# A change to a kernel

A Trainium2 kernel in raw Bass. Each change is traced through the code before it is run; then its result is given, and at the end why.

## The inputs

The reference program's inputs, by name, type and shape:

~~~text
x: float32 [8, 128, 128]
ctx_1024: float32 [8, 128, 128]
L0_attn_wq: float32 [1024, 128]
L0_attn_wk: float32 [1024, 128]
L0_attn_wv: float32 [1024, 128]
L0_attn_wo: float32 [128, 1024]
L0_xattn_Wq: float32 [128, 128]
L0_xattn_bq: float32 [128]
L0_xattn_Wk: float32 [128, 128]
L0_xattn_bk: float32 [128]
L0_xattn_Wv: float32 [128, 128]
L0_xattn_bv: float32 [128]
L0_ffn_Wg: float32 [128, 8]
L0_ffn_bg: float32 [8]
L0_ffn_We: float32 [128, 128]
L0_ffn_be: float32 [128]
L1_attn_W_attn: float32 [128, 384]
L1_attn_b_attn: float32 [384]
L1_attn_W_proj: float32 [128, 128]
L1_attn_b_proj: float32 [128]
L1_xattn_Wq: float32 [128, 128]
L1_xattn_Wk: float32 [128, 128]
L1_xattn_Wv: float32 [128, 128]
L1_ffn_w_gate: float32 [512, 128]
L1_ffn_w_up: float32 [512, 128]
L1_ffn_w_down: float32 [128, 512]
~~~

## The kernel

This version passes the check below. Parts that the changes do not touch are left out, as marked.

~~~python
from contextlib import ExitStack
import concourse.bass as bass
from concourse import mybir
ALU = mybir.AluOpType
ACT = mybir.ActivationFunctionType
F32 = mybir.dt.float32
F32R = mybir.dt.float32r
F16 = mybir.dt.float16
BF16 = mybir.dt.bfloat16
I32 = mybir.dt.int32
AX_X = mybir.AxisListType.X
P = 128
NB = 8
NTOK = NB * P
H = 16
DH0 = 64
G = 8
DH1 = 8
INNER = 512
NE = 8
NPAIR = NB // 2
TP = 2 * P
HP = 2 * H
QP = HP // 4
VW = 96
# ... lines 26 to 35 stand in the diff
TICKS0 = NQ + 3
T1 = NQ
GAP = 2
SCALE0 = DH0 ** -0.5
SCALE1 = DH1 ** -0.5
# ... lines 41 to 44 left out
NW = INNER * P
def decoder(nc, x_tok, x_T, ctx_T, wq0, wk0, wv0, wo0, xwq0, xbq0, xwk0, xbk0, xwv0, xbv0,
            wge, bge, wqk1, bqk1, wv1, bv1, wp1, bp1, xwq1, xwq1s, xwk1, xwk1s, xwv1,
            wgu, wdn, rot, decay, out):
    v_piece = nc.dram_tensor("v_piece", [NB, H, P, DH0], F32, kind="Internal").ap()
    k_piece = [nc.dram_tensor(f"k_piece{g}", [2, P, N[g] * P], F16, kind="Internal").ap() for g in MIDS]
    q_piece = [nc.dram_tensor(f"q_piece{g}", [3, P, N[g] * P], F16, kind="Internal").ap() for g in MIDS]
    with ExitStack() as ctx:
        def sb(name, shape, dt=F32):
            return ctx.enter_context(nc.sbuf_tensor(name, shape, dt))
        def sem(name):
            return ctx.enter_context(nc.semaphore(name))
        PS = ctx.enter_context(nc.psum_tensor("PS", [P, 8, 512], F32))
        xt = sb("xt", [P, NB, P])
        xT = sb("xT", [P, NTOK])
        cT = sb("cT", [P, NTOK])
# ... lines 61 to 68 left out
        V = sb("V", [P, 2, HP, VW])
        PT = sb("PT", [P, SLOTS_PT, 512])
        On = sb("On", [P, HP, DH0])
        OT = sb("OT", [P, 2, G, P])
        En = sb("En", [P, H, P], F16)
        rowmax = sb("rowmax", [P, P])
        MR = sb("MR", [P, 2, P], F16)
        ident = sb("ident", [P, P])
        ident_b = sb("ident_b", [P, P], BF16)
        maskq = sb("maskq", [P, P], BF16)
        maskk = sb("maskk", [P, P], BF16)
        res = sb("res", [P, NB, P])
# ... lines 81 to 97 left out
        wx1 = sb("wx1", [P, 5, P])
        rot_s = sb("rot_s", [P, 4, P])
        decay_s = sb("decay_s", [P, P])
        wgu_s = sb("wgu_s", [P, 2 * INNER])
        wdn_s = sb("wdn_s", [P, INNER])
# ... lines 103 to 109 stand in the diff
            return arena[:, i * n:(i + 1) * n]
        def flat(x):
            return x.rearrange("p a b -> p (a b)")
        KA = [part(0), part(3)]
        KB = [part(1), part(4)]
        QS = [part(2), part(5)]
        w0f, Vf, af = flat(w0[:]), V[:].rearrange("p a n c -> p (a n c)"), arena[:].bitcast(F32)
        ab = arena[:].bitcast(BF16)
        tB = w0f[:, 0:NTOK]
        mA, mC, kx0, vx0 = (w0f[:, NTOK + i * 512:NTOK + (i + 1) * 512] for i in range(4))
        stacks = [arena[:, 0:12288], arena[:, 12288:24576], Vf[:, 0:4096].bitcast(F16)]
        Kst, Qst = ([st.rearrange("p (i n t) -> p i n t", i=2, n=H)[:, i] for st in stacks] for i in range(2))
        VE = [af[:, 12288 + B0[g] * H * 32:12288 + (B0[g] + N[g]) * H * 32]
              for g in MIDS]
        o1 = Vf[:, 4096:5120].rearrange("p (i c) -> p i c", i=2)
# ... lines 125 to 148 stand in the diff
            return buf[:, n * P:(n + 1) * P]
        def by_column(buf, i):
            v = buf.rearrange("p (n a g t) -> p a g n t", a=2, g=G, t=8)
            return v[:, :, 2 * (i % 4):2 * (i % 4) + 2, :, :]
        def bank(i):
            return PS[:, i, :]
        named = {}
        def s(name):
            if name not in named:
                named[name] = sem(name)
# ... lines 159 to 165 stand in the diff
            banks = PJ[t % QP]
            return ((t // QP + 1, banks[k]),) if t < NQ - QP and k < len(banks) else ()
        def quad_bank(Q):
            return 3 if Q in (1, 3) else 2
        def z_max(b):
            return 4 * b - 3 if b else 0
        def z_out(o):
            return 4 * (o // 2) + 2 + o % 2 - (o // 2 == NB - 1)
# ... lines 174 to 187 stand in the diff
            F = 12 + 2 * N[g]
            steps = {"mid": (0, 2, 3, 4, 5, 6, 7, 8, 9, 11, 12, 13, 14, 15, 17, 18, 19, 20, 21),
                     "late": (0, 2, 3, 4, 6, 7, 9, 10, 11, *range(12, F + 1), F + 1, F + 3)}[kind]
            roots = {"mid": (0, 9, 15), "late": (0, 7, F + 1)}[kind]
            for i in steps:
                if kind == "late" and i == 12:
                    t, k = max((t, k), ffn_from)
                TICKS.setdefault((t, places[k]), []).append((kind, g, i))
                skip = 1 + (WAITS[kind] if i in roots and g in (0, 1, 3) else 0)
                if t >= TICKS0:
                    skip += SLACK[kind].get(i, 0)
                t, k = t + (k + skip) // len(places), (k + skip) % len(places)
                if i == F:
                    FFN_END[g] = t, k
            return t, k
        WAITS = {"mid": 2, "late": 3}
        SLACK = {"mid": {}, "late": {2: 1, 9: 1, 10: 3, 12: 2, 14: 2, 16: 2, 18: 2, 21: 14}}
        at = plan("mid", 0, 4 * LAST[0] + 6, 1, (0, 2))
# ... lines 206 to 212 stand in the diff
            for uses, at in ((q_use, 0), (k_use, 5)):
                for b in range(NB):
                    if 0 <= u - at - u1(b) < 4:
                        uses[b, u - at - u1(b)] = len(q_use) + len(k_use)
# ... lines 217 to 227 left out
        def _(sp):
            sp.dma_start(xT[:], x_T).then_inc(s("ld_x"), 16)
# ... lines 230 to 234 left out
            sp.dma_start(xt[:], x_tok).then_inc(s("ld_wo"), 16)
            sp.dma_start(cT[:], ctx_T).then_inc(s("ld_ctx"), 16)
            for dst, src in ((wx0[:, 0, :], xwq0), (wx0[:, 1, :], xwk0), (wx0[:, 2, :], xwv0),
# ... lines 238 to 241 left out
                sp.dma_start(dst, src).then_inc(s("ld_ctx"), 16)
            sp.dma_start(wgu_s[:], wgu).then_inc(s("ld_late"), 16)
            sp.dma_start(wdn_s[:], wdn).then_inc(s("ld_late"), 16)
            for dst, src in ((bvx0[:], xbv0.partition_broadcast(P)), (wge_s[:], wge),
# ... lines 246 to 249 left out
                sp.dma_start(dst, src).then_inc(s("ld_mid"), 16)
# ... lines 251 to 268 left out
            for h in MIDS:
                cols = slice(B0[h] * P, (B0[h] + N[h]) * P)
# ... lines 271 to 278 left out
                for r in range(2):
                    sp.dma_start(rows(Kst[h], r), k_piece[h].rearrange("i (d n) t -> (i d) (n t)", d=DH1))\
                        .then_inc(s(f"stack_in{h}"), 16)
                sp.wait_ge(s("q_out"), 48 * (h + 1))
                for r in range(2):
# ... lines 284 to 290 stand in the diff
        def tok(x, n=4):
            return x[:, 0:n * P].rearrange("p (b d) -> p b d", b=n)
        def tokens(x, g):
            return x[:, B0[g] * P:(B0[g] + N[g]) * P]
        def batches(x, g):
            return x[:, B0[g]:B0[g] + N[g]]
        def part_of(x, g):
            return x[:, 0:N[g] * P]
        @block.gpsimd
        def _(pool):
            step = [0]
            ts, tt = nc.gpsimd.tensor_scalar, nc.gpsimd.tensor_tensor
            def link(ins):
                step[0] += 1
                ins.then_inc(s("pool_step"), 1)
                pool.wait_ge(s("pool_step"), step[0])
# ... lines 307 to 346 left out
            def ternary(n):
                src, dst = ((wgu_s[:, 0:INNER], wgu_i[:, 0:INNER]),
# ... lines 349 to 351 left out
                ts(dst, src, MAGIC, None, ALU.subtract).then_inc(s("w_int"), 1)
# ... lines 353 to 379 left out
            def late(g, i):
# ... lines 381 to 393 left out
        def _(pe):
            mm, turn = nc.tensor.matmul, nc.tensor.transpose
            def tiles(g, dst, lhsT, rhs, shared=False):
                for b in range(N[g]):
                    c = slice(b * P, (b + 1) * P)
                    m = mm(dst[:, c], lhsT[:, c], rhs if shared else rhs[:, c], start=True, stop=True)
                return m
            def project(p, i):
                w, slot = i // 4, i % 2
                at = projected_at(p, i)
                if p == 0:
                    pe.wait_ge(s("hi"), 2 + i // 2 if i < 8 else 7)
# ... lines 406 to 410 left out
                if i >= 8:
# ... lines 412 to 415 left out
                    mm(bank(at), xh[:, x], w0h[:, 2, cols], start=False, stop=True).then_inc(s("proj_done"), 1)
                    return
                for gi in range(2):
                    g = slice((2 * (i % 4) + gi) * P, (2 * (i % 4) + gi + 1) * P)
                    dst = bank(at)[:, gi * TP:(gi + 1) * TP]
# ... lines 421 to 425 left out
            def scores_q(Q):
# ... lines 427 to 430 left out
                if Q >= 2:
                    pe.wait_ge(s("max_done"), Q if Q > AHEAD - 1 else Q - 1)
                for h in range(4):
                    n, dst = 4 * q + h, bank(quad_bank(Q))[:, h * P:(h + 1) * P]
# ... lines 435 to 437 left out
            def scores_k(Q):
                p, q, b = Q // QP, Q % QP, Q // 4
                if Q:
                    pe.wait_ge(s("exp_done"), Q)
# ... lines 442 to 444 left out
                for h in range(4):
                    n, dst = 4 * q + h, bank(3)[:, h * P:(h + 1) * P]
# ... lines 447 to 450 left out
            def weigh(Q):
                p, q = Q // QP, Q % QP
                pe.wait_ge(s("exp_done"), Q + 1)
                pe.wait_ge(*v_there(p, q))
                if Q:
                    pe.wait_ge(s("norm_done"), Q)
                else:
                    pe.wait_ge(s("v_ones"), 1)
                for j in range(2):
                    for a in range(2):
                        for h in range(2):
                            first, n = (2 * j + a) * VW, 2 * j + h
# ... lines 463 to 466 left out
            def turn_max(b):
# ... lines 468 to 473 left out
                turn(bank(5)[0:H, 0:P], rowmax[:, b * H:(b + 1) * H], ident[:]).then_inc(s("turn_done"), 1)
            def turn_out(o):
                pe.wait_ge(s("turn_free"), z_out(o))
                pe.wait_ge(s("norm_done"), 2 * o + 2)
                for r in range(4):
                    n = 8 * (o % 4) + 2 * r
                    m = turn(bank(5)[:, r * P:(r + 1) * P], On[:, n:n + 2, :], ident[:])
                m.then_inc(s("turn_done"), 1)
            def project_out(b):
# ... lines 483 to 485 left out
                for g in range(G):
                    m = mm(bank(5)[:, 0:P], OT[:, b % 2, g, :], wo[:, g, :], start=(g == 0), stop=(g == G - 1))
                m.then_inc(s("turn_done"), 1)
            def project_next(t, k):
                for p, i in next_projection(t, k):
                    project(p, i)
# ... lines 492 to 498 stand in the diff
                if i == 0:
                    if g == 0:
# ... lines 501 to 503 left out
                        pe.wait_ge(s("ve_done"), g)
                    mm(part_of(bank(6), g), wx0[:, 1, :], tokens(cT, g), start=True, stop=True).then_inc(s("pe_kx0"), 1)
# ... lines 506 to 512 stand in the diff
                    mm(part_of(bank(7), g), wx0[:, 0, :], tokens(xT, g), start=True, stop=True).then_inc(s("pe_q0"), 1)
                if i == 5:
                    pe.wait_ge(s("q0"), g + 1)
                    tiles(g, part_of(bank(6), g), part_of(mA, g), part_of(kx0, g)).then_inc(s("pe_s0"), 1)
                if i == 7:
                    pe.wait_ge(s("exp0"), g + 1)
                    for b in range(N[g]):
                        m = turn(part_of(bank(7), g)[:, b * P:(b + 1) * P], mC[:, b * P:(b + 1) * P], ident[:])
                    m.then_inc(s("pe_p0"), 1)
                if i == 8:
# ... lines 523 to 529 stand in the diff
                        pe.wait_ge(s("ld_mid"), 160)
                    for b in range(N[g]):
                        m = mm(bank(6 + b // 2)[:, (b % 2) * 256:(b % 2) * 256 + P + NE],
# ... lines 533 to 539 stand in the diff
                if i == 20:
                    mm(part_of(bank(6), g), w1[:, 0, :], tokens(xT, g), start=True, stop=True).then_inc(s("pe_q1a"), 1)
                if i == 21:
# ... lines 543 to 550 stand in the diff
                pe.wait_ge(s(f"stack_in{g}"), 64)
# ... lines 552 to 558 stand in the diff
                    n, part_ = 4 * q + h, dst[:, h * P:(h + 1) * P]
                    if of_keys:
                        mm(part_, K[:, n, t], Q[:, n, t], start=False, stop=False)
                        m = mm(part_, En[:, n, :], MR[:, b % 2, :], start=False, stop=(h == 3))
                    else:
                        m = mm(part_, Q[:, n, t], K[:, n, t], start=False, stop=(h == 3))
# ... lines 565 to 571 stand in the diff
                        pe.wait_ge(s("o1_out"), b)
                for r in range(4):
                    g = GROUP[b]
                    n = (b - B0[g]) * H + 4 * q + r
                    m = mm(bank(3)[32 * r:32 * r + 32, q * P:(q + 1) * P], VE[g][:, 32 * n:32 * n + 32],
                           PT[:, v % SLOTS_PT, r * P:(r + 1) * P], start=True, stop=True)
                m.then_inc(s("pv1_done"), 1)
            def scores(u):
                for b in range(NB):
                    if 0 <= u - u1(b) < 4:
# ... lines 582 to 588 stand in the diff
                                pe.wait_ge(s(read), outs)
                        if b:
                            pe.wait_ge(s("mr1_done"), b)
                        turn(bank(4)[0:H, 0:P], rowmax[:, b * H:(b + 1) * H], ident[:])\
                            .then_inc(s("pe_mt1"), 1)
                for b in range(NB):
                    if 5 <= u - u1(b) < 9:
                        scores1(k_use[b, u - u1(b) - 5], b, u - u1(b) - 5, True)
            def outputs(u):
                for b in range(NB):
                    if 6 <= u - u1(b) < 10:
                        weigh1(b, u - u1(b) - 6)
                for b in range(NB):
                    steps = out_step(b, u)
                    if steps:
                        pe.wait_ge(s("mr1_done"), len([c for c in range(NB) if u1(c) + 4 <= u]))
                    if 0 in steps:
                        pe.wait_ge(s("o1_out"), b + 1)
                        if b:
                            pe.wait_ge(s("res1_done"), b)
                        for q in range(4):
                            m = turn(bank(4)[:, q * P:(q + 1) * P], o1[:, b % 2, q * P:(q + 1) * P], ident[:])
                        m.then_inc(s("pe_ot1"), 1)
                    if 1 in steps:
                        pe.wait_ge(s("on1_done"), b + 1)
                        turn(bank(4)[:, 0:P], On1, ident[:]).then_inc(s("pe_on1"), 1)
                    if 2 in steps:
                        pe.wait_ge(s("onT1_done"), b + 1)
                        mm(bank(4)[:, P:2 * P], OnT1, wp1_s[:], start=True, stop=True).then_inc(s("pe_y1"), 1)
            def late(g, i):
                if i == 0:
                    if g == LATES[0]:
                        pe.wait_ge(s("turn_free"), 8 * NPAIR)
# ... lines 622 to 657 stand in the diff
                            pe.wait_ge(s("h_done"), before[-1] + 1)
                        for k in range(2):
                            m = mm(bank(gate_bank(b) + k), x5T[g][:, (b - B0[g]) * P:(b - B0[g] + 1) * P],
                                   wgu_i[:, k * INNER:(k + 1) * INNER], start=True, stop=True)
                        m.then_inc(s("pe_gu"), 1)
# ... lines 663 to 679 stand in the diff
                for kind, g, i in TICKS.get((t, k), ()):
                    (mid if kind == "mid" else late)(g, i)
# ... lines 682 to 684 left out
            for Q in range(AHEAD):
                scores_q(Q)
# ... lines 687 to 722 left out
        def _(act):
            fn = nc.scalar.activation
            act.wait_ge(s("ld_x"), 16)
            fn(xh[:], xT[:], ACT.Copy).then_inc(s("hi"), 1)
            for w in range(3):
                for j in range(2):
                    act.wait_ge(s(("ld_wk", "ld_wq", "ld_wv")[w] + str(j)), 16)
                    cols = slice(512 * j, 512 * j + 512)
                    fn(w0h[:, w, cols], w0[:, w, cols], ACT.Copy).then_inc(s("hi"), 1)
            def empty_projection(p, i):
                at = projected_at(p, i)
                src = bank(at).rearrange("p (g n t) -> p g n t", g=2, t=8)
                act.wait_ge(s("proj_done"), NPROJ * p + i + 1)
                if i < 8:
                    if p >= 2:
                        act.wait_ge(s("sk_done"), QP * (p - 1))
                    dst = by_column((KA, QS)[i // 4][p % 2][0:64, :], i)
# ... lines 740 to 742 left out
                else:
# ... lines 744 to 746 left out
                    fn(v_half(h)[:, (i % 2) * 512:(i % 2) * 512 + 512], bank(at), ACT.Copy)\
                        .then_inc(s("vn_in") if p == 0 else pj_free[i % 2], 1)
            def exp0(Q):
                act.wait_ge(s("sk_done"), Q + 1)
                if Q >= SLOTS_PT:
                    act.wait_ge(s("pv_done"), Q - SLOTS_PT + 1)
                fn(PT[:, Q % SLOTS_PT, :], bank(3), ACT.Exp, scale=SCALE0).then_inc(s("exp_done"), 1)
            def empty_next(t, k):
                for p, i in next_projection(t, k):
# ... lines 756 to 767 stand in the diff
                    fn(part_of(kx0, g), part_of(bank(6), g), ACT.Identity, bias=bx0[:, 1:2]).then_inc(s("kx0"), 1)
                    act.wait_ge(s("pe_vx0"), g + 1)
                    fn(part_of(vx0, g), part_of(bank(7), g), ACT.Copy).then_inc(s("vx0"), 1)
# ... lines 771 to 777 stand in the diff
                if i == 6:
                    act.wait_ge(s("sub0"), g + 1)
                    fn(part_of(mC, g), part_of(mC, g), ACT.Exp, scale=SCALEX).then_inc(s("exp0"), 1)
                if i == 7:
                    act.wait_ge(s("pe_p0"), g + 1)
                    fn(part_of(mA, g), part_of(bank(7), g), ACT.Copy).then_inc(s("p0T"), 1)
# ... lines 784 to 797 stand in the diff
                        act.wait_ge(s("v_out0"), 16 * NPAIR)
                        act.wait_ge(s("v_out1"), 16 * NPAIR)
                    fn(tokens(kph, g), part_of(bank(7), g), ACT.Identity, bias=b1[:, 1:2]).then_inc(s("kp_hi"), 1)
                if i == 20:
                    act.wait_ge(s("pe_q1a"), g + 1)
                    fn(tokens(qph, g), part_of(bank(6), g), ACT.Identity, bias=b1[:, 0:1]).then_inc(s("qp_hi"), 1)
            def scores(u):
                for b in range(NB):
                    if 5 <= u - u1(b) < 9:
                        q = u - u1(b) - 5
                        v, w = 4 * b + q, k_use[b, q]
# ... lines 809 to 816 stand in the diff
                        act.wait_ge(s("pe_on1"), b + 1)
                        fn(OnT1, bank(4)[:, 0:P], ACT.Copy).then_inc(s("onT1_done"), 1)
                    if u - u1(b) == 9:
                        act.wait_ge(s("pv1_done"), 4 * b + 4)
                        if b >= 2:
                            act.wait_ge(s("pe_ot1"), b - 1)
                        fn(o1[:, b % 2, :], bank(3), ACT.Copy).then_inc(s("o1_out"), 1)
# ... lines 824 to 839 stand in the diff
                        act.wait_ge(s("gu_scale"), g - 2)
                    for b in gates_at(g, j):
# ... lines 842 to 844 left out
                        fn(th[g][:, b % 2, :], bank(gate_bank(b)), ACT.Silu if g == LATES[-1] else ACT.Tanh,
                           scale=sm8[:, 4, b:b + 1])\
                            .then_inc(s("tanh"), 1)
                    if j:
                        b = B0[g] + j - 1
# ... lines 850 to 856 stand in the diff
                    fn(hb[g][:, b % 2, :], hb[g][:, b % 2, :], ACT.Copy, bias=MAGIC,
                       scale=hs[:, 2 * (g - 3) + b % 2, 2:3]).then_inc(s("h_round"), 1)
                if i == 15 + 2 * N[g]:
                    normalise(g, 2)
            def run(t, k):
                for kind, g, i in TICKS.get((t, k), ()):
                    (mid if kind == "mid" else late)(g, i)
# ... lines 864 to 884 left out
        def _(dve):
            step = [0]
            V_ = nc.vector
            tt, ts, stt = V_.tensor_tensor, V_.tensor_scalar, V_.scalar_tensor_tensor
            def link(ins):
                step[0] += 1
                ins.then_inc(s("dve_step"), 1)
                dve.wait_ge(s("dve_step"), step[0])
            def over(x, n, width):
                return x.unsqueeze(1).broadcast_to([P, n, width])
            def across(x, n, width):
                return x.unsqueeze(2).broadcast_to([P, n, width])
            dve.wait_ge(s("hi"), 1)
            tt(xl[:], xT[:], xh[:].bitcast(F32), ALU.subtract).then_inc(s("lo"), 1)
            for w in range(3):
                for j in range(2):
                    cols = slice(512 * j, 512 * j + 512)
                    dve.wait_ge(s("hi"), 2 * w + j + 2)
# ... lines 903 to 911 left out
            def maxima(Q):
                dve.wait_ge(s("sq_done"), Q + 1)
                V_.reduce_max(rowmax[:, 4 * Q:4 * Q + 4], tok(bank(quad_bank(Q))), AX_X)\
                    .then_inc(s("max_done"), 1)
            def negated_maxima(event, count, src, b, done):
                dve.wait_ge(s(event), count)
                link(ts(MR[0:H, b % 2, :], src[0:H, 0:P], -1.0, None, ALU.mult))
                stt(MR[32:32 + H, b % 2, :], src[0:H, 0:P], -1.0, MR[0:H, b % 2, :],
                    ALU.mult, ALU.subtract).then_inc(s(done), 1)
# ... lines 921 to 926 left out
            def normalize(Q):
                n = 4 * (Q % QP)
                o = bank(4)[:, 0:4 * VW].rearrange("p (n d) -> p n d", n=4)
                dve.wait_ge(s("pv_done"), Q + 1)
                if Q >= QP:
                    dve.wait_ge(s("turn_done"), z_out((Q - QP) // 2) + 1)
# ... lines 933 to 935 left out
            def place_out(o):
# ... lines 937 to 939 left out
                dst = OT[:, b % 2, :, :].rearrange("p g (m t) -> p m g t", t=8)
                if b >= 2 and o % 2 == 0:
                    dve.wait_ge(s("turn_done"), z_y(b - 2) + 1)
                V_.tensor_copy(dst[:, 8 * (o % 2):8 * (o % 2) + 8], src).then_inc(s("turn_free"), 1)
            def add_out(b):
# ... lines 945 to 947 left out
                tt(res[:, b, :], bank(5)[:, 0:P], xt[:, b, :], ALU.add).then_inc(s("turn_free"), 1)
# ... lines 949 to 952 left out
            def moments(g, k, *last):
                if last:
                    dve.wait_ge(*last)
                for b in range(B0[g], B0[g] + N[g]):
                    m = V_.bn_stats(stats[:, b, :], res[:, b, :])
                link(m)
                for b in range(B0[g], B0[g] + N[g]):
# ... lines 960 to 969 stand in the diff
                    moments(g, 0, s("turn_free"), z_y(LAST[g]) + 1)
                if i == 5:
                    dve.wait_ge(s("pe_s0"), g + 1)
                    link(V_.reduce_max(sm8[:, 0, hb4], tok(part_of(bank(6), g), N[g]), AX_X))
                    tt(tok(part_of(mC, g), N[g]), tok(part_of(bank(6), g), N[g]), across(sm8[:, 0, hb4], N[g], P), ALU.subtract).then_inc(s("sub0"), 1)
                if i == 7:
                    dve.wait_ge(s("exp0"), g + 1)
                    link(V_.reduce_sum(sm8[:, 1, hb4], tok(part_of(mC, g), N[g]), AX_X))
                    link(V_.reciprocal(sm8[:, 2, hb4], sm8[:, 1, hb4]))
                if i == 8:
                    dve.wait_ge(s("x1b"), g + 1)
                    dve.wait_ge(s("pe_o0"), g + 1)
                    for j in range(N[g]):
                        b = B0[g] + j
# ... lines 984 to 988 left out
                if i == 13:
# ... lines 990 to 996 left out
                    tt(l4, l4, across(sm8[:, 0, hb4], N[g], NE), ALU.subtract).then_inc(s("gate_sub"), 1)
# ... lines 998 to 1012 left out
                if i == 20:
                    dve.wait_ge(s("qp_hi"), g + 1)
                    stt(tokens(qpl, g), part_of(bank(6), g), b1[:, 0:1], tokens(qph, g), ALU.add, ALU.subtract)\
                        .then_inc(s("qp_lo"), 1)
                if i == 21:
                    dve.wait_ge(s("ve_ones"), 1)
                    dve.wait_ge(s("pe_v1a"), g + 1)
                    tt(VE[g].rearrange("p (b n c) -> p b n c", b=N[g], n=H)[:, :, :, 0:DH1],
                       part_of(bank(7), g).rearrange("p (b n c) -> p b n c", b=N[g], n=H),
                       bv1_s[:].rearrange("p (n c) -> p n c", n=H).unsqueeze(1).broadcast_to([P, N[g], H, DH1]),
                       ALU.add).then_inc(s("ve_done"), 1)
            def scores(u):
                for b in range(NB):
                    if 0 <= u - u1(b) < 4:
# ... lines 1027 to 1034 stand in the diff
                        negated_maxima("pe_mt1", b + 1, bank(4), b, "mr1_done")
            def outputs(u):
                for b in range(NB):
                    if 0 in out_step(b, u):
                        o = bank(4).rearrange("p (n c) -> p n c", n=H)
                        dve.wait_ge(s("pe_ot1"), b + 1)
                        link(V_.reciprocal(rec[:, b % 2, :], o[:, :, DH1]))
                        if b:
                            dve.wait_ge(s("pe_on1"), b)
                        tt(On1.rearrange("p (n c) -> p n c", n=H), o[:, :, 0:DH1],
                           across(rec[:, b % 2, :], H, DH1), ALU.mult).then_inc(s("on1_done"), 1)
                    if 2 in out_step(b, u):
                        dve.wait_ge(s("x3b"), GROUP[b] + 1)
                        dve.wait_ge(s("pe_y1"), b + 1)
# ... lines 1049 to 1055 stand in the diff
                if g != LATES[-1]:
                    link(stt(h, silu, 1.0, bank(gate_bank(b)), ALU.add, ALU.mult))
                    silu = h
                stt(h, bank(gate_bank(b) + 1), sm8[:, 5, b:b + 1], silu, ALU.mult, ALU.mult)\
                    .then_inc(s("h_done"), 1)
                dve.wait_ge(s("h_done"), b + 1)
                link(V_.tensor_reduce(sc[:, 0:1], h, AX_X, ALU.max, apply_absolute_value=True))
# ... lines 1063 to 1069 stand in the diff
                    dve.wait_ge(s("pe_hT"), b - 1)
                ts(hi[g][:, b % 2, :], h, MAGIC + 127.0, MAGIC, ALU.min, ALU.subtract).then_inc(s("h_int"), 1)
# ... lines 1072 to 1100 stand in the diff
                        dve.wait_ge(*normalised(g, 1, j))
                    link(V_.tensor_reduce(sm8[:, 0, hb4], batches(xt, g), AX_X, ALU.max,
                                          apply_absolute_value=True))
                    link(ts(sm8[:, 1, hb4], sm8[:, 0, hb4], 1e-5, 1.0 / 127.0, ALU.max, ALU.mult))
                    link(V_.reciprocal(sm8[:, 2, hb4], sm8[:, 1, hb4]))
                    for j in range(N[g]):
                        b = B0[g] + j
                        m = ts(x5r[g][:, j * P:(j + 1) * P], xt[:, b, :], sm8[:, 2, b:b + 1], MAGIC,
                               ALU.mult, ALU.add)
                    link(m)
                    ts(part_of(x5q[g], g), part_of(x5r[g], g), MAGIC + 127.0, MAGIC, ALU.min, ALU.subtract).then_inc(s("x5q"), 1)
                    last = g == LATES[-1]
                    link(ts(sm8[:, 4, hb4], sm8[:, 1, hb4], wscl[:, 0:1], 1.0 if last else 0.5, ALU.mult, ALU.mult))
# ... lines 1114 to 1138 left out
            for t in range(TICKS0):
# ... lines 1140 to 1150 left out
                if t == 2:
                    dve.wait_ge(s("pe_wsum"), 1)
                    link(ts(wscl[:, 0:3], bank(6)[:, 0:3], 1.0 / NW, 1e-5, ALU.mult, ALU.max))
                    V_.reciprocal(wscl[:, 4:7], wscl[:, 0:3]).then_inc(s("w_scale"), 1)
# ... lines 1155 to 1175 left out
def kernel(**inputs):
# ... lines 1177 to 1187 left out
    scale = base[None, :] ** (pos / f32(512.0))[:, None]
# ... lines 1189 to 1196 left out
    ahead = pos[None, :] - pos[:, None]
# ... lines 1198 to 1226 left out
~~~

## The check

Each version is built for the chip and then run in the instruction-level simulator with its race detector on. The run must end, and the outputs must be finite and agree with the reference within bounds. A version can fail by a data race, a semaphore race, a deadlock, NaN or inf, wrong values, a read of memory that it has not written, or a refusal by the build. The simulator fills memory that was never written with NaN and refuses most reads of bytes that still belong to an earlier tile.

## Change 1, to the kernel above

~~~diff
--- before.py
+++ after.py
@@ -26,10 +26,10 @@
 VN_COLS = DH0 + 4
 NPROJ = 12
 SLOTS_PT = 3
-N = (3, 3, 2, 4, 4)
-B0 = (0, 3, 6, 0, 4)
+N = (3, 3, 2, 4, 2, 2)
+B0 = (0, 3, 6, 0, 4, 6)
 LAST = tuple(b + n - 1 for b, n in zip(B0, N))
-MIDS, LATES = (0, 1, 2), (3, 4)
+MIDS, LATES = (0, 1, 2), (3, 4, 5)
 GROUP = tuple(g for g in MIDS for _ in range(N[g]))
 NQ = NPAIR * QP
 AHEAD = 5
@@ -103,7 +103,7 @@
         wabs = sb("wabs", [P, 4])
         wscl = sb("wscl", [P, 8])
         ones = sb("ones", [P, P])
-        hs = sb("hs", [P, 4, 4])
+        hs = sb("hs", [P, 6, 4])
         sm8 = sb("sm8", [P, 8, NB])
         lgt = sb("lgt", [P, NB, NE])
         def part(i, n=4096):
@@ -125,24 +125,32 @@
         On1, OnT1 = Vf[:, 5120:5120 + P], Vf[:, 5120 + P:5120 + 2 * P]
         VNh = VN[:].bitcast(F16)
         kph, kpl, qph, qpl = (VNh[:, i * NTOK:(i + 1) * NTOK] for i in range(4))
-        def two(first, offset, n, where=af):
-            return dict(zip(LATES, (where[:, x + first:x + first + n] for x in (0, offset))))
-        def ring(both):
-            return {g: x.rearrange("p (i c) -> p i c", i=2) for g, x in both.items()}
-        lA, lC, lD, lE = (dict(zip(LATES, (x, Vf[:, i * 512:(i + 1) * 512])))
+        Onf, OTf = flat(On[:]), OT[:].rearrange("p b g c -> p (b g c)")
+        Onb, wgub = Onf.bitcast(BF16), wgu_s[:].bitcast(BF16)
+        def three(first, offset, n, own, where=af):
+            return {3: where[:, first:first + n], 4: own, 5: where[:, offset + first:offset + first + n]}
+        def ring(sets):
+            return {g: x.rearrange("p (i c) -> p i c", i=2) for g, x in sets.items()}
+        lA, lC, lD, lE = ({3: x, 4: Onf[:, i * TP:(i + 1) * TP], 5: Vf[:, i * 512:(i + 1) * 512]}
                           for i, x in enumerate((mA, mC, kx0, vx0)))
-        kx1, vx1, x5r = (two(i * 512, 6144, 512) for i in range(3))
-        hb, th = (ring(two(1536 + i * 1024, 6144, 1024)) for i in range(2))
-        x5q, x5T = (two(7168 + i * 512, 12288, 512, ab) for i in range(2))
-        hi, hT = (ring(two(8192 + i * 1024, 12288, 1024, ab)) for i in range(2))
-        LBANKS = {3: (5, 6, 7), 4: (4, 0, 1)}
+        kx1, vx1, x5r = (three(i * 512, 6144, 512, Onf[:, (4 + i) * TP:(5 + i) * TP]) for i in range(3))
+        hb, th = (ring(three(1536 + i * 1024, 6144, 1024, OTf[:, i * 1024:(i + 1) * 1024])) for i in range(2))
+        x5q, x5T = (three(7168 + i * 512, 12288, 512, Onb[:, 14 * TP + i * TP:14 * TP + (i + 1) * TP], ab)
+                    for i in range(2))
+        hi, hT = (ring(three(8192 + i * 1024, 12288, 1024, wgub[:, i * 1024:(i + 1) * 1024], ab))
+                  for i in range(2))
+        LTILES = {3: (PS[:, 5, :], PS[:, 6, :], PS[:, 7, :]),
+                  4: (PS[:, 5, TP:2 * TP], PS[:, 2, 0:TP], PS[:, 2, TP:2 * TP]),
+                  5: (PS[:, 4, 0:TP], PS[:, 3, 0:TP], PS[:, 3, TP:2 * TP])}
+        def late_of(b):
+            return LATES[(b >= B0[4]) + (b >= B0[5])]
         def gate_bank(b):
-            return 6 if b < B0[-1] else 2 * (b % 2)
+            return 0 if b in (4, 6) else 6
         def gates_at(g, j):
-            ahead = int(g == LATES[-1])
+            ahead = int(g != LATES[0])
             return [B0[g] + k for k in (range(ahead + 1) if j == 0 else (j + ahead,)) if k < N[g]]
-        def down_bank(b):
-            return LBANKS[LATES[b >= B0[-1]]][0]
+        def down_tile(b):
+            return LTILES[late_of(b)][0]
         wob = flat(wo[:]).bitcast(BF16)
         wgu_i, wdn_i = wob[:, 0:2 * INNER], wob[:, 2 * INNER:3 * INNER]
         def head(buf, n):
@@ -159,7 +167,7 @@
             return named[name]
         qk_in = [sem("qk_in0"), sem("qk_in1")]
         pj_free = [sem("pj_free0"), sem("pj_free1")]
-        s1_free = [sem(f"s1_free{i}") for i in range(3)]
+        s1_free = [sem(f"s1_free{i}") for i in range(2)]
         block = ctx.enter_context(nc.Block())
         PJ = ((0, 1, 2), (3, 4, 5), (6, 7), (8,), (9,), (10,), (11,), ())
         def next_projection(t, k):
@@ -174,14 +182,14 @@
         def z_y(b):
             return 4 * b + 4 - (b == NB - 1)
         def u1(b):
-            return 4 * b + (GAP if b >= B0[-1] else 0)
+            return 4 * b + (GAP if b >= B0[LATES[1]] else 0)
         def out_step(b, u):
             i = u - u1(b) - 10
             return (0, 1, 2) if i == 0 and b == NB - 1 else (i,) if 0 <= i <= 2 and b < NB - 1 else ()
         def normalised(g, k, j):
             if g != LATES[-1]:
                 return s(f"xn{g}"), N[g] * k + j + 1
-            return (s("xn4"), 2 * k + j + 1) if j < 2 else (s("xn4_dve"), 2 * k + j - 1)
+            return (s("xn5"), k + 1) if j == 0 else (s("xn5_dve"), k + 1)
         FFN_END = {}
         TICKS = {}
         def plan(kind, g, t, k, places, ffn_from=(0, 0)):
@@ -206,7 +214,9 @@
         at = plan("mid", 1, *max((at[0] + 1, 0), (4 * LAST[1] + 7, 0)), (0, 1, 2))
         at = plan("mid", 2, *max((at[0] + 1, 0), (4 * LAST[2] + 7, 0)), (1,))
         at = plan("late", 3, *max(at, (T1 + u1(LAST[3]) + 13, 0)), (0, 1))
-        at = max(at, plan("late", 4, T1 + u1(LAST[4]) + 11, 0, (0, 1), FFN_END[3]))
+        after1 = T1 + u1(NB - 1) + 11, 0
+        at = max(at, plan("late", 4, T1 + u1(LAST[4]) + 13, 0, (0, 1), max(FFN_END[3], after1)))
+        at = max(at, plan("late", 5, *after1, (0, 1), FFN_END[4]))
         TICKS1 = at[0] + 1 - T1
         q_use, k_use = {}, {}
         for u in range(TICKS1):
@@ -284,7 +294,7 @@
                     sp.dma_start(rows(Qst[h], r), q_piece[h][r:r + 2].rearrange("i (d n) t -> (i d) (n t)", d=DH1))\
                         .then_inc(s(f"stack_in{h}"), 16)
             for b in range(NB):
-                g = LATES[b >= B0[-1]]
+                g = late_of(b)
                 sp.wait_ge(*normalised(g, 2, b - B0[g]))
                 sp.dma_start(out[b], xt[:, b, :]).then_inc(s("out_sem"), 16)
             sp.wait_ge(s("out_sem"), 16 * NB)
@@ -492,7 +502,7 @@
             def turn_x(g, k, at):
                 for b in range(N[g]):
                     pe.wait_ge(*normalised(g, k, b))
-                    m = turn(bank(at)[:, b * P:(b + 1) * P], xt[:, B0[g] + b, :], ident[:])
+                    m = turn(at[:, b * P:(b + 1) * P], xt[:, B0[g] + b, :], ident[:])
                 m.then_inc(s(f"pe_x{g}"), 1)
                 return
             def mid(g, i):
@@ -506,7 +516,7 @@
                     tiles(g, part_of(bank(7), g), tokens(cT, g), wx0[:, 2, :], True).then_inc(s("pe_vx0"), 1)
                 if i == 3:
                     pe.wait_ge(s("kx0"), g + 1)
-                    turn_x(g, 0, 6)
+                    turn_x(g, 0, bank(6))
                 if i == 4:
                     pe.wait_ge(s("vx0"), g + 1)
                     pe.wait_ge(s(f"xT{g}"), 1)
@@ -523,7 +533,7 @@
                     pe.wait_ge(s("p0T"), g + 1)
                     tiles(g, part_of(bank(6), g), part_of(mA, g), part_of(vx0, g)).then_inc(s("pe_o0"), 1)
                 if i == 12:
-                    turn_x(g, 1, 7)
+                    turn_x(g, 1, bank(7))
                 if i == 13:
                     pe.wait_ge(s(f"xT{g}"), 2)
                     if g == 0:
@@ -533,7 +543,7 @@
                                tokens(xT, g)[:, b * P:(b + 1) * P], wge_s[:], start=True, stop=True)
                     m.then_inc(s("pe_ffn"), 1)
                 if i == 18:
-                    turn_x(g, 2, 6)
+                    turn_x(g, 2, bank(6))
                 if i == 19:
                     pe.wait_ge(s(f"xT{g}"), 3)
                     mm(part_of(bank(7), g), w1[:, 1, :], tokens(xT, g), start=True, stop=True).then_inc(s("pe_k1a"), 1)
@@ -543,8 +553,8 @@
                     pe.wait_ge(s("kp_lo"), g + 1)
                     tiles(g, part_of(bank(7), g), tokens(xT, g), w1[:, 2, :], True).then_inc(s("pe_v1a"), 1)
             def scores1(w, b, q, of_keys):
-                if w >= 3:
-                    pe.wait_ge(s1_free[w % 3], w // 3)
+                if w >= 2:
+                    pe.wait_ge(s1_free[w % 2], w // 2)
                 else:
                     pe.wait_ge(s("max_done"), NQ)
                 g = GROUP[b]
@@ -552,7 +562,7 @@
                 if of_keys:
                     pe.wait_ge(s("mr1_done"), b + 1)
                 t = slice((b - B0[g]) * P, (b - B0[g] + 1) * P)
-                K, Q, dst = Kst[g], Qst[g], bank(w % 3)
+                K, Q, dst = Kst[g], Qst[g], bank(w % 2)
                 mm(dst, ident_b[:], (maskk if of_keys else maskq)[:].unsqueeze(1).broadcast_to([P, 4, P]),
                    start=True, stop=False)
                 for h in range(4):
@@ -565,7 +575,7 @@
                 m.then_inc(s("scores1_done"), 1)
             def weigh1(b, q):
                 v, w = 4 * b + q, k_use[b, q]
-                pe.wait_ge(s1_free[w % 3], w // 3 + 1)
+                pe.wait_ge(s1_free[w % 2], w // 2 + 1)
                 if q == 0:
                     pe.wait_ge(s("ve_done"), GROUP[b] + 1)
                     if b:
@@ -582,7 +592,7 @@
                         scores1(q_use[b, u - u1(b)], b, u - u1(b), False)
                     if u - u1(b) == 4:
                         w = q_use[b, 3]
-                        pe.wait_ge(s1_free[w % 3], w // 3 + 1)
+                        pe.wait_ge(s1_free[w % 2], w // 2 + 1)
                         for at, read in ((10, "on1_done"), (11, "onT1_done"), (12, "res1_done")):
                             outs = len([c for c in range(NB) if u1(c) + at < u])
                             if outs:
@@ -622,36 +632,38 @@
                         pe.wait_ge(s("qp_lo"), 3)
                         pe.wait_ge(s("ve_done"), 3)
                     else:
-                        pe.wait_ge(s("res1_done"), NB)
-                    mm(part_of(bank(LBANKS[g][1]), g), wx1[:, 2, :], tokens(cT, g), start=True, stop=True)
-                    mm(part_of(bank(LBANKS[g][2]), g), wx1[:, 3, :], tokens(cT, g), start=True, stop=True).then_inc(s("pe_k1"), 1)
-                    tiles(g, part_of(bank(LBANKS[g][0]), g), tokens(cT, g), wx1[:, 4, :], True).then_inc(s("pe_vx1"), 1)
+                        pe.wait_ge(s("res1_done"), B0[g] + N[g])
+                    mm(part_of(LTILES[g][1], g), wx1[:, 2, :], tokens(cT, g), start=True, stop=True)
+                    mm(part_of(LTILES[g][2], g), wx1[:, 3, :], tokens(cT, g), start=True, stop=True).then_inc(s("pe_k1"), 1)
+                    tiles(g, part_of(LTILES[g][0], g), tokens(cT, g), wx1[:, 4, :], True).then_inc(s("pe_vx1"), 1)
                 if i == 3:
                     pe.wait_ge(s("vx1"), g - 2)
-                    turn_x(g, 0, LBANKS[g][0])
+                    turn_x(g, 0, LTILES[g][0])
                 if i == 4:
                     pe.wait_ge(s("k1_mul"), g - 2)
                     pe.wait_ge(s(f"xT{g}"), 1)
-                    mm(part_of(bank(LBANKS[g][1]), g), wx1[:, 0, :], tokens(xT, g), start=True, stop=True)
-                    mm(part_of(bank(LBANKS[g][2]), g), wx1[:, 1, :], tokens(xT, g), start=True, stop=True).then_inc(s("pe_q"), 1)
+                    mm(part_of(LTILES[g][1], g), wx1[:, 0, :], tokens(xT, g), start=True, stop=True)
+                    mm(part_of(LTILES[g][2], g), wx1[:, 1, :], tokens(xT, g), start=True, stop=True).then_inc(s("pe_q"), 1)
                 if i == 6:
                     pe.wait_ge(s("k1_rot"), g - 2)
                     pe.wait_ge(s("q_rot"), g - 2)
-                    tiles(g, part_of(bank(LBANKS[g][0]), g), part_of(kx1[g], g), part_of(lA[g], g)).then_inc(s("pe_sx1"), 1)
+                    tiles(g, part_of(LTILES[g][0], g), part_of(kx1[g], g), part_of(lA[g], g)).then_inc(s("pe_sx1"), 1)
                 if i == 7:
                     pe.wait_ge(s("sx1"), g - 2)
-                    tiles(g, part_of(bank(LBANKS[g][1]), g), part_of(lD[g], g), part_of(vx1[g], g)).then_inc(s("pe_ox1"), 1)
+                    tiles(g, part_of(LTILES[g][1], g), part_of(lD[g], g), part_of(vx1[g], g)).then_inc(s("pe_ox1"), 1)
                 if i == 11:
                     pe.wait_ge(s("x5q"), g - 2)
                     for b in range(N[g]):
                         c = slice(b * P, (b + 1) * P)
-                        m = turn(bank(LBANKS[g][0]).bitcast(BF16)[:, c], x5q[g][:, c], ident_b[:])
+                        m = turn(LTILES[g][0].bitcast(BF16)[:, c], x5q[g][:, c], ident_b[:])
                     m.then_inc(s("pe_x5T"), 1)
                 if 12 <= i <= 12 + 2 * N[g] and i % 2 == 0:
                     j = i // 2 - 6
                     if j == 0:
                         pe.wait_ge(s("x5T"), g - 2)
                         pe.wait_ge(s("w_int"), 3)
+                    if g == LATES[1] and j == 0:
+                        pe.wait_ge(s("res1_done"), NB)
                     for b in gates_at(g, j):
                         before = [c for c in range(b) if gate_bank(c) == gate_bank(b)]
                         if before:
@@ -663,17 +675,17 @@
                     if j:
                         down(B0[g] + j - 1)
             def down(b):
-                g = LATES[b >= B0[-1]]
+                g = late_of(b)
                 pe.wait_ge(s("h_int"), b + 1)
                 if b:
                     pe.wait_ge(s("res_f1"), b)
                 for c in range(4):
-                    m = turn(bank(down_bank(b)).bitcast(BF16)[:, c * P:(c + 1) * P],
+                    m = turn(down_tile(b).bitcast(BF16)[:, c * P:(c + 1) * P],
                              hi[g][:, b % 2, c * P:(c + 1) * P], ident_b[:])
                 m.then_inc(s("pe_hT"), 1)
                 pe.wait_ge(s("hT"), b + 1)
                 for c in range(4):
-                    m = mm(bank(down_bank(b))[:, 0:P], hT[g][:, b % 2, c * P:(c + 1) * P],
+                    m = mm(down_tile(b)[:, 0:P], hT[g][:, b % 2, c * P:(c + 1) * P],
                            wdn_i[:, c * P:(c + 1) * P], start=(c == 0), stop=(c == 3))
                 m.then_inc(s("pe_down"), 1)
             def run(t, k):
@@ -756,12 +768,12 @@
                     empty_projection(p, i)
             def normalise(g, k):
                 act.wait_ge(s(f"rstd{g}"), k + 1)
-                for b in range(B0[g], B0[g] + (2 if g == LATES[-1] else N[g])):
+                for b in range(B0[g], B0[g] + (1 if g == LATES[-1] else N[g])):
                     fn(xt[:, b, :], res[:, b, :], ACT.Identity, bias=shift[:, b:b + 1],
                        scale=rstd[:, b:b + 1]).then_inc(s(f"xn{g}"), 1)
             def copy_x(g, k, at):
                 act.wait_ge(s(f"pe_x{g}"), k + 1)
-                fn(tokens(xT, g), part_of(bank(at), g), ACT.Copy).then_inc(s(f"xT{g}"), 1)
+                fn(tokens(xT, g), part_of(at, g), ACT.Copy).then_inc(s(f"xT{g}"), 1)
             def mid(g, i):
                 if i == 0:
                     act.wait_ge(s("pe_kx0"), g + 1)
@@ -771,7 +783,7 @@
                 if i == 2:
                     normalise(g, 0)
                 if i == 3:
-                    copy_x(g, 0, 6)
+                    copy_x(g, 0, bank(6))
                 if i == 4:
                     act.wait_ge(s("pe_q0"), g + 1)
                     fn(part_of(mA, g), part_of(bank(7), g), ACT.Identity, bias=bx0[:, 0:1]).then_inc(s("q0"), 1)
@@ -784,14 +796,14 @@
                 if i == 11:
                     normalise(g, 1)
                 if i == 12:
-                    copy_x(g, 1, 7)
+                    copy_x(g, 1, bank(7))
                 if i == 14:
                     act.wait_ge(s("gate_sub"), g + 1)
                     fn(batches(lgt, g), batches(lgt, g), ACT.Exp).then_inc(s("gate_exp"), 1)
                 if i == 17:
                     normalise(g, 2)
                 if i == 18:
-                    copy_x(g, 2, 6)
+                    copy_x(g, 2, bank(6))
                 if i == 19:
                     act.wait_ge(s("pe_k1a"), g + 1)
                     if g == 0:
@@ -809,8 +821,8 @@
                         act.wait_ge(s("scores1_done"), w + 1)
                         if v >= SLOTS_PT:
                             act.wait_ge(s("pv1_done"), v - SLOTS_PT + 1)
-                        fn(PT[:, v % SLOTS_PT, :], bank(w % 3), ACT.Exp, scale=SCALE1)\
-                            .then_inc(s1_free[w % 3], 1)
+                        fn(PT[:, v % SLOTS_PT, :], bank(w % 2), ACT.Exp, scale=SCALE1)\
+                            .then_inc(s1_free[w % 2], 1)
             def outputs(u):
                 for b in range(NB):
                     if 1 in out_step(b, u):
@@ -824,16 +836,16 @@
             def late(g, i):
                 if i == 0:
                     act.wait_ge(s("pe_vx1"), g - 2)
-                    fn(part_of(vx1[g], g), part_of(bank(LBANKS[g][0]), g), ACT.Copy).then_inc(s("vx1"), 1)
+                    fn(part_of(vx1[g], g), part_of(LTILES[g][0], g), ACT.Copy).then_inc(s("vx1"), 1)
                 if i == 2:
                     normalise(g, 0)
                 if i == 3:
-                    copy_x(g, 0, LBANKS[g][0])
+                    copy_x(g, 0, LTILES[g][0])
                 if i == 9:
                     normalise(g, 1)
                 if i == 11:
                     act.wait_ge(s("pe_x5T"), g - 2)
-                    fn(part_of(x5T[g], g), bank(LBANKS[g][0]).bitcast(BF16)[:, 0:N[g] * P], ACT.Copy).then_inc(s("x5T"), 1)
+                    fn(part_of(x5T[g], g), LTILES[g][0].bitcast(BF16)[:, 0:N[g] * P], ACT.Copy).then_inc(s("x5T"), 1)
                 if 12 <= i <= 12 + 2 * N[g] and i % 2 == 0:
                     j = i // 2 - 6
                     if j == 0:
@@ -850,7 +862,7 @@
                         act.wait_ge(s("pe_hT"), b + 1)
                         if b >= 2:
                             act.wait_ge(s("pe_down"), b - 1)
-                        fn(hT[g][:, b % 2, :], bank(LBANKS[g][0]).bitcast(BF16)[:, 0:INNER], ACT.Copy).then_inc(s("hT"), 1)
+                        fn(hT[g][:, b % 2, :], LTILES[g][0].bitcast(BF16)[:, 0:INNER], ACT.Copy).then_inc(s("hT"), 1)
                 if 13 <= i < 12 + 2 * N[g] and i % 2:
                     b = B0[g] + (i - 13) // 2
                     act.wait_ge(s("h_scale"), b + 1)
@@ -960,10 +972,10 @@
                     m = V_.bn_aggr(mv[:, b, :], stats[:, b, :])
                 m.then_inc(s(f"moments{g}"), 1)
                 if g == LATES[-1]:
-                    dve.wait_ge(s("rstd4"), k + 1)
-                    for b in range(B0[g] + 2, B0[g] + 4):
+                    dve.wait_ge(s("rstd5"), k + 1)
+                    for b in range(B0[g] + 1, B0[g] + N[g]):
                         ts(xt[:, b, :], res[:, b, :], mv[:, b, 0:1], rstd[:, b:b + 1], ALU.subtract, ALU.mult)\
-                            .then_inc(s("xn4_dve"), 1)
+                            .then_inc(s("xn5_dve"), 1)
             def mid(g, i):
                 hb4 = slice(B0[g], B0[g] + N[g])
                 if i == 0:
@@ -1027,8 +1039,8 @@
                         q = u - u1(b)
                         w = q_use[b, q]
                         dve.wait_ge(s("scores1_done"), w + 1)
-                        V_.reduce_max(rowmax[:, b * H + 4 * q:b * H + 4 * q + 4], tok(bank(w % 3)), AX_X)\
-                            .then_inc(s1_free[w % 3], 1)
+                        V_.reduce_max(rowmax[:, b * H + 4 * q:b * H + 4 * q + 4], tok(bank(w % 2)), AX_X)\
+                            .then_inc(s1_free[w % 2], 1)
                     if u - u1(b) == 4:
                         if b >= 2:
                             dve.wait_ge(s("scores1_done"), k_use[b - 2, 3] + 1)
@@ -1049,7 +1061,7 @@
                         tt(res[:, b, :], bank(4)[:, P:2 * P], tB[:, b * P:(b + 1) * P], ALU.add)\
                             .then_inc(s("res1_done"), 1)
             def hidden_product(b):
-                g = LATES[b >= B0[-1]]
+                g = late_of(b)
                 h, sc = hb[g][:, b % 2, :], hs[:, 2 * (g - 3) + b % 2, :]
                 dve.wait_ge(s("tanh"), b + 1)
                 silu = th[g][:, b % 2, :]
@@ -1063,7 +1075,7 @@
                 link(ts(sc[:, 1:2], sc[:, 0:1], 1e-5, 1.0 / 127.0, ALU.max, ALU.mult))
                 V_.reciprocal(sc[:, 2:3], sc[:, 1:2]).then_inc(s("h_scale"), 1)
             def hidden_whole(b):
-                g = LATES[b >= B0[-1]]
+                g = late_of(b)
                 h, sc = hb[g][:, b % 2, :], hs[:, 2 * (g - 3) + b % 2, :]
                 dve.wait_ge(s("h_round"), b + 1)
                 if b >= 2:
@@ -1072,29 +1084,29 @@
                 link(ts(sm8[:, 6, b:b + 1], sc[:, 1:2], wscl[:, 2:3], None, ALU.mult))
             def add_down(b):
                 dve.wait_ge(s("pe_down"), b + 1)
-                stt(res[:, b, :], bank(down_bank(b))[:, 0:P], sm8[:, 6, b:b + 1], xt[:, b, :],
+                stt(res[:, b, :], down_tile(b)[:, 0:P], sm8[:, 6, b:b + 1], xt[:, b, :],
                     ALU.mult, ALU.add).then_inc(s("res_f1"), 1)
             def late(g, i):
                 hb4 = slice(B0[g], B0[g] + N[g])
                 if i == 0:
                     moments(g, 0, s("res1_done"), B0[g] + N[g])
                     dve.wait_ge(s("pe_k1"), g - 2)
-                    tt(tok(part_of(lD[g], g), N[g]), tok(part_of(bank(LBANKS[g][1]), g), N[g]), over(rot_s[:, 2, :], N[g], P), ALU.mult)
-                    tt(tok(part_of(lC[g], g), N[g]), tok(part_of(bank(LBANKS[g][2]), g), N[g]), over(rot_s[:, 3, :], N[g], P), ALU.mult).then_inc(s("k1_mul"), 1)
+                    tt(tok(part_of(lD[g], g), N[g]), tok(part_of(LTILES[g][1], g), N[g]), over(rot_s[:, 2, :], N[g], P), ALU.mult)
+                    tt(tok(part_of(lC[g], g), N[g]), tok(part_of(LTILES[g][2], g), N[g]), over(rot_s[:, 3, :], N[g], P), ALU.mult).then_inc(s("k1_mul"), 1)
                     dve.wait_ge(s("k1_mul"), g - 2)
                     tt(part_of(kx1[g], g), part_of(lD[g], g), part_of(lC[g], g), ALU.add).then_inc(s("k1_rot"), 1)
                 if i == 4:
                     dve.wait_ge(s("pe_q"), g - 2)
-                    tt(tok(part_of(lA[g], g), N[g]), tok(part_of(bank(LBANKS[g][1]), g), N[g]), over(rot_s[:, 0, :], N[g], P), ALU.mult)
-                    tt(tok(part_of(lE[g], g), N[g]), tok(part_of(bank(LBANKS[g][2]), g), N[g]), over(rot_s[:, 1, :], N[g], P), ALU.mult).then_inc(s("q_mul"), 1)
+                    tt(tok(part_of(lA[g], g), N[g]), tok(part_of(LTILES[g][1], g), N[g]), over(rot_s[:, 0, :], N[g], P), ALU.mult)
+                    tt(tok(part_of(lE[g], g), N[g]), tok(part_of(LTILES[g][2], g), N[g]), over(rot_s[:, 1, :], N[g], P), ALU.mult).then_inc(s("q_mul"), 1)
                     dve.wait_ge(s("q_mul"), g - 2)
                     tt(part_of(lA[g], g), part_of(lA[g], g), part_of(lE[g], g), ALU.add).then_inc(s("q_rot"), 1)
                 if i == 6:
                     dve.wait_ge(s("pe_sx1"), g - 2)
-                    tt(tok(part_of(lD[g], g), N[g]), tok(part_of(bank(LBANKS[g][0]), g), N[g]), over(decay_s[:], N[g], P), ALU.mult).then_inc(s("sx1"), 1)
+                    tt(tok(part_of(lD[g], g), N[g]), tok(part_of(LTILES[g][0], g), N[g]), over(decay_s[:], N[g], P), ALU.mult).then_inc(s("sx1"), 1)
                 if i == 7:
                     dve.wait_ge(s("pe_ox1"), g - 2)
-                    link(tt(batches(res, g), tok(part_of(bank(LBANKS[g][1]), g), N[g]), batches(xt, g), ALU.add))
+                    link(tt(batches(res, g), tok(part_of(LTILES[g][1], g), N[g]), batches(xt, g), ALU.add))
                     moments(g, 1)
                 if i == 10:
                     for j in range(N[g]):
~~~

### Trace

**1. The diff, hunk by hunk.**
- `N`, `B0`, `LATES`: late groups become 3 (batches 0-3), 4 (4-5), 5 (6-7). `LAST = (2,5,7,3,5,7)`.
- `hs` grows to 6 rows.
- Buffers: group 5 takes the old group 4 areas (`Vf`, `af` at 6144, `ab` at 12288). Group 4 gets new areas in `On`, `OT`, `wgu_s`. `LTILES` replaces `LBANKS`: group 3 has banks 5, 6, 7; group 4 has the upper half of bank 5 and both halves of bank 2; group 5 has the lower half of bank 4 and both halves of bank 3. `gate_bank` is 0 for b=4, 6, else 6. `ahead` is 1 for groups 4 and 5.
- `s1_free` ring goes from 3 to 2 (banks 0, 1) on PE, ACT and DVE.
- `u1` uses `B0[LATES[1]]`. `normalised` uses `xn5`, `xn5_dve`; `moments` waits `rstd5`.
- `plan`: group 4 starts at `T1+u1(5)+13`, group 5 at `after1`.
- `turn_x` and `copy_x` take a view.
- PE `late` step 0 waits `res1_done >= B0[g]+N[g]`. A new wait `res1_done >= NB` stands at group 4, j=0.
- Most of the rest renames `bank(LBANKS..)` to `LTILES` and `down_tile`.

**2. Sizes.**
- `On` has 32·64 = 2048 fp32 per partition. `lA..lE[4]` take 0-1023; `kx1, vx1, x5r` take 1024-1791. `x5q` is bf16 3584-3839 and `x5T` 3840-4095, which is fp32 1792-2047. The regions are disjoint and fill the tensor exactly.
- `OT` has 2048 fp32: `hb` 1024, `th` 1024.
- `wgub` has 2048 bf16: `hi` 1024, `hT` 1024.
- The `hs` index `2*(g-3)+b%2` reaches 5, inside 6.
- A half bank is 256 fp32 = `N[g]*P` for N=2, and 512 bf16, which holds the four transposes of `down`.
- `u1` keeps the threshold b>=4.

**3. Schedule by hand.** NQ = 4·8 = 32, T1 = 32, TICKS0 = 35, u1 = 0, 4, 8, 12, 18, 22, 26, 30. Two places per tick; position p = 2t+k.
- Group 3 starts at t = 32+12+13 = 57 (the end of mid 2 lies near t=58 and may shift it slightly; line 205-208 gives mid 2 a start near 35-36 with 19 steps, one per tick, no waits for g=2, so it ends near 55). So p=114.
- Group 3 is in `(0,1,3)`, so roots 0 and 7 skip 4. Steps: 0@114, 2@118, 3@120, 4@121, 6@122, 7@123, 9@127, 10@129, 11@133, 12@134, 13@137, 14@138, 15@141, 16@142, 17@145, 18@146, 19@149, 20@150. `FFN_END[3]` = 151.
- Group 4 starts at t = 32+22+13 = 67, p=134, with no root waits. Steps: 0@134, 2@135, 3@137, 4@138, 6@139, 7@140, 9@141, 10@143, 11@147, 12@max(148, 151, 146) = 151.
- Group 5 starts at t=73, p=146: 0@146, 2@147, 3@149, 4@150, 6@151, 7@152.
- Group 4's attention steps therefore interleave with group 3's FFN steps 12-20.

**4. Does bank 5 now have two users at once?** Group 3's `down_tile` is `PS[:, 5, :]`. Its bf16 view `[:, 0:512]` is bytes 0-1023, and the `mm` writes fp32 columns 0-127. Group 4's tile 0 is bytes 1024-2047. The bytes are disjoint, but the bank and all four quadrants are the same. The Trainium skill, page "PSUM — Partial Sum Buffer", states that two engines touching one bank and quadrant collide even at disjoint columns, and that the guard must be by bank rather than by address. Before the change the second group had `LBANKS` 4, 0, 1 and never used bank 5.

**5. First pair, p=134.**
- `TICKS` lists group 3 step 12, then group 4 step 0. PE waits `x5T >= 1` before the gates, so ACT's read of bank 5 at step 11 is finished.
- PE's `tiles(...)` into the upper half of bank 5 follows in queue order. ACT's `vx1` copy waits `pe_vx1 >= 2`.
- At 137 PE waits `vx1 >= 2`, then `turn_x` writes bank 5. This pair is ordered.

**6. p=138.**
- PE, group 3 step 14 (j=1): gate for b=1, then `down(0)`. It waits `h_int >= 1` and writes transposes into bank 5.
- ACT's `copy_x(4, 0, ..)` at 137 reads the upper half of bank 5 and raises `xT4`. PE waits `xT4` only in group 4 step 4, which comes after group 3 step 14.
- Could `h_int >= 1` order it? `h_int` follows `h_round`, raised by ACT in group 3 step 13 at 137, which precedes `copy_x` of group 4 at the same place. That gives no order.
- The gate wait `h_done >= 1` follows the tanh of b=0 at 134, also earlier.
- So the PE write in `down(0)` and the ACT read in `copy_x` meet in bank 5 with nothing between them.

**7. p=138-139, a second pair.**
- DVE `add_down(0)` waits `pe_down >= 1` and reads bank 5 columns 0-127. PE group 4 step 6 writes the upper half after waiting `k1_rot`, `q_rot >= 2`.
- The place of the `add_down` call on DVE is left out, so this pair cannot be settled.
- DVE's `sx1` read at 139 against `down(1)` at 142: PE waited `sx1 >= 2` at 140, which closes it.

**8. Bank 2.** The ring no longer uses bank 2, and phase 0 is finished by `max_done >= NQ`. Group 4 writes its halves in steps 0, 4, 7. Step 4 waits `k1_mul`. Step 7 writes the lower half after `sx1`, which DVE raises after `q_mul`. These are ordered.

**9. Ring of two.** `scores1` waits `s1_free[w%2] >= w//2`. Each w has one consumer, ACT or DVE. Use w cannot be consumed before PE writes it, and PE waits for w-2 first, so increments are serialised. Per tick `scores(u)` issues at most one q use and one k use, and their consumers depend only on earlier PE work. No cycle shows.

**10. Group 5 and gates.**
- Step 0 waits `res1_done >= 8`, after the last use of banks 3 and 4 in phase 1.
- Gates: b=4 takes banks 0, 1 behind the new `res1_done >= NB` wait. b=5 takes banks 6, 7 with `h_done >= 4`, raised for b=3 near 146-149. b=6 waits `h_done >= 5`, b=7 waits `h_done >= 6`.
- `th` slots b%2 of group 4 are its own.
- `down(4)` waits `res_f1 >= 4`, so it is ordered after group 3's last read of bank 5.
- Group 4 step 11 at 147 transposes into bank 5 after `x5q` only. ACT's `x5T` copy of it faces `down(3)` at 150, whose `h_int` follows `h_round` at 149, after that copy on ACT.

**11. Reused SBUF.** `On` and `OT` are free once `turn_free >= 32` has been awaited at group 3 step 0. `wgu_s` is last read by `ternary`, covered by PE's `w_int >= 3`, which precedes `h_done` and so the `hi` write. The GpSimd `late` lines are left out. `xn5` and `xn5_dve` each count one per k, matching `k + 1`.

**12. Weighing.** Sizes, counts and the ring close, and no deadlock appears. The fault met first is the sharing of bank 5: step 6 shows a PE write and an ACT read in one bank and quadrant with no semaphore chain between them. The bytes are disjoint, so values may come out right, and the outcome turns on the conflict being counted per bank. The schedule positions rest partly on omitted loop lines, but the overlap of the two groups spans many ticks. The forecast is a PSUM bank conflict reported as a data race.

Verdict before the run: it fails with a data race (chance of passing: 30 in 100).

### Result

The version failed with a data race.

~~~text
PsumBankConflict: PSUM bank conflict (core 0): PE WRITE(PS) and the earlier Activation READ(PS) both use PSUM bank 5, partitions 0-31, and nothing orders them: the earlier instruction is Activation instruction #236 and engine PE is only synchronized with Activation instructions through #235.
Prior Instruction I-3831 : ACT Activation wait:S[pe_x4]>=1 out=[dt.float32@xT_set+512:[[1024, 128], [1, 256]]] in=[dt.float32@PS_set+2816:[[4096, 128], [1, 256]], 0, 1, 0] func=ActivationFunctionType.Copy  update:S[xT4]++1
Current Instruction I-3124 :  PE Matmult wait:S[h_int]>=1 out=[dt.bfloat16@PS_set+5120:[[8192, 128], [1, 128]]] in=[dt.bfloat16@ident_b_set:[[128, 128], [1, 128]], dt.bfloat16@arena_set+8192:[[32768, 128], [1, 128]]] start_tensor_calc=True stop_tensor_calc=True is_transpose=True tile_size=(128, 128) tile_position=(0, 0) 
~~~

## Trying a fix

Steps 4 and 6 found this fault. Activation #236 is `copy_x(4, 0, ...)`, reading `PS` bank 5; I-3124 is the first transpose of `down(0)`, waiting only `h_int`. PE knows Activation through #235. Group 4's `LTILES` tile 0 must leave group 3's bank 5.

~~~diff
--- before.py
+++ after.py
@@ -141,5 +141,5 @@
                   for i in range(2))
         LTILES = {3: (PS[:, 5, :], PS[:, 6, :], PS[:, 7, :]),
-                  4: (PS[:, 5, TP:2 * TP], PS[:, 2, 0:TP], PS[:, 2, TP:2 * TP]),
+                  4: (PS[:, 2, 0:TP], PS[:, 2, 0:TP], PS[:, 2, TP:2 * TP]),
                   5: (PS[:, 4, 0:TP], PS[:, 3, 0:TP], PS[:, 3, TP:2 * TP])}
         def late_of(b):
@@ -636,4 +636,7 @@
                     mm(part_of(LTILES[g][1], g), wx1[:, 2, :], tokens(cT, g), start=True, stop=True)
                     mm(part_of(LTILES[g][2], g), wx1[:, 3, :], tokens(cT, g), start=True, stop=True).then_inc(s("pe_k1"), 1)
+                if i == 2:
+                    if g == LATES[1]:
+                        pe.wait_ge(s("k1_mul"), g - 2)
                     tiles(g, part_of(LTILES[g][0], g), tokens(cT, g), wx1[:, 4, :], True).then_inc(s("pe_vx1"), 1)
                 if i == 3:
@@ -835,5 +838,5 @@
                         fn(o1[:, b % 2, :], bank(3), ACT.Copy).then_inc(s("o1_out"), 1)
             def late(g, i):
-                if i == 0:
+                if i == 2:
                     act.wait_ge(s("pe_vx1"), g - 2)
                     fn(part_of(vx1[g], g), part_of(LTILES[g][0], g), ACT.Copy).then_inc(s("vx1"), 1)
~~~

Bank 5 is left to group 3. Group 4's tiles 0 and 1 take turns in bank 2: `k1_mul`, `vx1`, `xT4`, `q_rot`, `sx1` and `x5q` each close one reader before the next PE write. The new risk is a deadlock, since PE now waits for DVE's step 0 one place later, a spacing already used from step 6 to step 7. The left-out loops and Pool lines may hide a second fault. Chance of passing: 72 in 100.

The patched version passed the check.

The run confirms the cause and the patch, as one: no race and no deadlock is left. The patched version was not run on a chip. It cures the fault, since group 4 leaves bank 5. It gives up the separate tile 0 of group 4, whose `pe_vx1` matmuls now wait for DVE. The move to step 2 also takes in groups 3 and 5, whose tiles 0 and 1 stay apart, so no alias asks for it there.

## Why change 1 failed

The bank rule decides this case. The Trainium skill, "PSUM — Partial Sum Buffer", forbids two engines in one bank and quadrant at once, disjoint columns included, and the checker applies that rule. Before the change, `LBANKS` gave the second late group bank 4 for this tile.

By that page a chip is harmed when the two overlap: status 1004 and mostly wrong data for the reader (not run).

The trace in hindsight. The forecast before the run was right. Step 6 decided it, naming the reported pair, on the bank rule of step 4.

Step 3 is false on mid 2 in "a start near 35-36" and "near t=58". Mid 0 returns t=27 and mid 1 t=36, so mid 2 starts at 37, runs its last step at 55 and returns 56. That is below 57, so p=114 and all later positions hold.

Steps 7 and 11 rested on left-out lines (the `add_down` call, GpSimd `late`). The pair `add_down(0)` against group 4 step 6 stays unshown, but the patched version cannot have it, since group 4 leaves bank 5. The result settles step 12's doubt: the checker counts by bank.

To carry over. When a change packs tiles of two interleaved groups into halves of one PSUM bank, lay out the schedule and find a semaphore chain between every access of one group and every access of the other on a different engine in the same 32-partition quadrant. Disjoint columns do not separate them.
